# A change to a kernel

A Trainium2 kernel in Tile. Each change is traced through the code before it is run; then its result is given, and at the end why.

## The inputs

From the reference program:

~~~python
kernel_name = 'mk_cond_resid_d1_seqx_r2_c37050'
_drawn_inputs = setup_inputs
def setup_inputs(seed: int=0):
    np.random.seed(seed)
    _w = jnp.asarray
    def _rec_inputs():
        import jax
        import jax.numpy as jnp
        _rk = jax.random.key(seed)
        x = 7.22e-05 + 1 * jax.random.normal(jax.random.fold_in(_rk, 1), (8, 512, 1024), jnp.float32)
        _lenS = 512 - jax.random.randint(jax.random.fold_in(_rk, 7), (8,), 0, max(1, 512 // 4) + 1, jnp.int32)
        _lenS2 = 512 - jax.random.randint(jax.random.fold_in(_rk, 8), (8,), 0, max(1, 512 // 4) + 1, jnp.int32)
        cond_2048 = jax.random.bernoulli(jax.random.fold_in(_rk, 11), 0.5063, (8, 1024)).astype(jnp.float32)
        return (x, cond_2048)
    x, cond_2048 = _rec_inputs()
    def _L0_cond_setup():
        import jax, jax.numpy as jnp
        import numpy as np
        NH = 8
        NEG = -1e+30
        key = jax.random.key(seed)
        k1, k2, k3, k4 = jax.random.split(key, 4)
        B, D, T = (4, 512, 1024)
        x = jax.random.normal(k1, (B, D, T), dtype=jnp.float32)
        mask = jax.random.randint(k2, (B, T), 0, 2).astype(jnp.float32)
        lim = float(np.sqrt(6.0 / (D + D)))
        Wq = jax.random.uniform(k3, (D, D), dtype=jnp.float32, minval=-lim, maxval=lim)
        Wo = jax.random.uniform(k4, (D, D), dtype=jnp.float32, minval=-lim, maxval=lim)
        return {'x': x, 'mask': mask, 'Wq': Wq, 'Wo': Wo}
    _L0_cond_all = _L0_cond_setup()
    _L0_cond_in = {k: v for k, v in _L0_cond_all.items() if k in ('Wq', 'Wo')}
    del _L0_cond_all
    return {'x': x, 'cond_2048': cond_2048, 'L0_cond_Wq': _L0_cond_in['Wq'], 'L0_cond_Wo': _L0_cond_in['Wo']}
def setup_inputs(seed=0):
    import zlib
    import numpy as np
    out = dict(_drawn_inputs(seed))
    spreads = {}
    factors = {}
    for name, (base, spread) in spreads.items():
        noise = np.random.default_rng([zlib.crc32(name.encode()), seed]).standard_normal(out[name].shape)
        drawn = base * np.exp(spread * noise) if base else spread * noise
        out[name] = jnp.asarray(drawn.astype(out[name].dtype))
    for name, factor in factors.items():
        out[name] = (out[name] * factor).astype(out[name].dtype)
    return out
~~~

## The kernel

This version passes the check below. Parts that the changes do not touch are left out, as marked.

~~~python
import math
from collections import deque
from contextlib import ExitStack
import concourse.bass as bass
import concourse.tile as tile
from concourse import mybir
from concourse.masks import make_identity
from concourse._compat import with_exitstack
F32 = mybir.dt.float32
I32 = mybir.dt.int32
AF = mybir.ActivationFunctionType
ALU = mybir.AluOpType
AX = mybir.AxisListType
PSUM = bass.MemoryType.PSUM
DRAM = bass.MemoryType.DRAM
NH = 8
NEG = -1e30
BIG = 3.0e38
Q = 32
SHORT = 544
LONG = 576
TINY = 1e-26
@with_exitstack
def attention_of_all_tokens(ctx, tc, x, mask, out, ident, wqT, woT):
    nc = tc.nc
    B, D, T = x.shape
    P = 128
    DK = D // NH
    SCALE = 1.0 / math.sqrt(DK)
    ND = D // P
    NT = T // P
    NB = 512
    NN = T // NB
    G = NB // P
    A = P // Q
    sb = ctx.enter_context(tc.tile_pool(name="gsb", bufs=2))
    ps = ctx.enter_context(tc.tile_pool(name="gps", bufs=2, space=PSUM))
    dr = ctx.enter_context(tc.tile_pool(name="gdr", bufs=2, space=DRAM))
    def bank(name):
        return ps.tile([P, NB], F32, tag="t", name=name, bufs=4)
    xs, cqs, ncs, npens = {}, {}, {}, {}
    def load_batch(b):
        xs[b] = []
        for c in range(ND):
            xt = sb.tile([P, T], F32, tag="x", name=f"x_{b}_{c}", bufs=ND)
            nc.sync.dma_start(xt, x[b, c * P : (c + 1) * P, :])
            xs[b].append(xt)
    def load_mask(b):
        cq = sb.tile([P, NT], F32, tag="cq", name=f"cq_{b}")
        with nc.allow_non_contiguous_dma(reason="a column of the mask"):
            nc.sync.dma_start(cq, mask[b].rearrange("(t p) -> p t", p=P))
        n = sb.tile([P, NB], F32, tag="nc", name=f"nc_{b}")
# ... lines 53 to 58 left out
        npen = sb.tile([P, T], F32, tag="npen", name=f"npen_{b}")
# ... lines 60 to 63 left out
    def prep_tasks(b, pr):
        nm = f"{b}_{pr}"
        qT = sb.tile([P, T], F32, tag="qT", name=f"qT_{nm}", bufs=1)
        def project(n):
            cols = slice(n * NB, (n + 1) * NB)
            pq = bank(f"pq_{nm}_{n}")
            for dc in range(ND):
                nc.tensor.matmul(
                    pq,
                    wqT[:, dc, pr * P : (pr + 1) * P],
                    xs[b][dc][:, cols],
                    start=(dc == 0),
                    stop=(dc == ND - 1),
                )
            nc.scalar.copy(qT[:, cols], pq)
            if n < NN - 1:
                return
            for h in range(2):
                rows = slice(h * DK, (h + 1) * DK)
                q2 = sb.tile([P, T], F32, tag="q2", name=f"q2_{nm}_{h}", bufs=3)
                nc.sync.dma_start(q2[0:DK, :], qT[rows, :])
                nc.sync.dma_start(q2[DK:P, 0:NB], qT[rows, NB:T])
                nc.sync.dma_start(q2[DK:P, NB:T], qT[rows, 0:NB])
                k2 = sb.tile([P, NB], F32, tag="k2", name=f"k2_{nm}_{h}", bufs=3)
                nc.gpsimd.tensor_tensor(k2, q2[:, 0:NB], ncs[b], ALU.mult)
                q2s[b, pr, h], k2s[b, pr, h] = q2, k2
        def values():
            v = sb.tile([P, T], F32, tag="v", name=f"v_{nm}", bufs=1)
            nc.vector.transpose(
                v.rearrange("p (j b) -> p b j", j=Q), qT.rearrange("p (b j) -> p b j", j=Q)
            )
            vds[b, pr] = dr.tile([P, T], F32, tag="vd", name=f"vd_{nm}", bufs=3)
            nc.sync.dma_start(vds[b, pr], v)
        return [lambda n=n: project(n) for n in range(NN)] + [values]
    vds = {}
    def spread(b, pr, h):
        if (b, pr) not in vds:
            return
        v4 = sb.tile([P, DK, T // Q], F32, tag="v4", name=f"v4_{b}_{pr}_{h}", bufs=2)
        for a in range(A):
            nc.sync.dma_start(
                v4[a * Q : (a + 1) * Q, :, :].rearrange("i (d j) b -> i d (j b)", d=2),
                vds[b, pr][h * DK : (h + 1) * DK, :].rearrange("(d i) n -> i d n", i=Q),
            )
        v4s[b, pr, h] = v4
    es, rs, sums, ris, tes, rbs, cTs, avs = {}, {}, {}, {}, {}, {}, {}, {}
    def scores(u):
        b, pr, h, c = u
        nm = "%d_%d_%d_%d" % u
        q2, k2 = q2s[b, pr, h], k2s[b, pr, h]
        s = ps.tile([P, T], F32, tag="s", name=f"s_{nm}")
# ... lines 115 to 123 left out
        if c == 0:
            sums[b, pr, h] = sb.tile([P, NT], F32, tag="sum", name=f"sum_{nm}")
            rs[b, pr, h] = sb.tile([P, T // Q, NT, Q], F32, tag="r", name=f"r_{nm}")
        e = sb.tile([P, T], F32, tag="e", name=f"e_{nm}", bufs=3)
        least = sb.tile([P, 1], F32, tag="least", name=f"least_{nm}", bufs=4)
# ... lines 129 to 134 left out
        es[u] = e
    def turn(u):
        b, pr, h, c = u
        nc.vector.transpose(
            rs[b, pr, h][:, :, c, :], es.pop(u).rearrange("p (b j) -> p b j", j=Q)
        )
    def invert(head):
        ris[head] = sb.tile([P, NT], F32, tag="ri", name="ri_%d_%d_%d" % head)
        nc.vector.reciprocal(ris[head], sums.pop(head))
    def shares(head):
        b, pr, h = head
# ... lines 146 to 149 left out
        rt = sb.tile([NT, P], F32, tag="rt", name=f"rt_{nm}")
        nc.scalar.copy(rt, pt[:NT, :P])
        row = dr.tile([NT, P], F32, tag="row", name=f"row_{nm}")
        nc.sync.dma_start(row, rt)
        if h == 0:
            rbs[b, pr] = sb.tile([P, T], F32, tag="rb", name=f"rb_{nm}", bufs=1)
# ... lines 156 to 159 left out
    def attend(head, part):
        b, pr, h = head
# ... lines 162 to 180 left out
        if h == 0:
            tes[b, pr] = [
                sb.tile([P, NT, A, Q], F32, tag=f"te{m}", name=f"te{m}_{nm}", bufs=1)
                for m in range(2)
            ]
            cTs[b, pr] = [
                sb.tile([P, NB], F32, tag="cT", name=f"cT_{nm}_{n}", bufs=10) for n in range(NN)
# ... lines 188 to 207 left out
    def output(b, ec, n):
        nm = f"{b}_{ec}_{n}"
        cols = slice(n * NB, (n + 1) * NB)
        xr = sb.tile([P, NB], F32, tag="xr", name=f"xr_{nm}")
        nc.sync.dma_start(xr, x[b, ec * P : (ec + 1) * P, cols])
        po = bank(f"po_{nm}")
        for dc in range(ND):
            nc.tensor.matmul(
                po,
                woT[:, dc, ec * P : (ec + 1) * P],
                cTs[b, dc][n],
                start=(dc == 0),
                stop=(dc == ND - 1),
            )
        o = sb.tile([P, NB], F32, tag="o", name=f"o_{nm}")
        nc.scalar.copy(o, po)
        nc.gpsimd.tensor_tensor(o, o, xr, ALU.add)
        nc.scalar.dma_start(out[b, ec * P : (ec + 1) * P, cols], o)
# ... lines 226 to 270 left out
def attention_of_kept_tokens(ctx, tc, x, mask, wq, wo, out, ident, wqT, woT, verdict, flag):
    nc = tc.nc
    B, D, T = x.shape
    P = 128
    DK = D // NH
    SCALE = 1.0 / math.sqrt(DK)
    ND = D // P
    NT = T // P
    NB = 512
    NN = T // NB
    G = NB // P
    A = P // Q
    NQ = 4
    NC = -(-LONG // P)
    LAST = NC - 1
    LP = LAST * P
    W = NC * P
    assert LP < SHORT < LONG == LP + DK and DK == P // 2
    NK = KH = END = 0
    sizes, places = [], []
    def fit_to(n):
        nonlocal NK, KH, END
        NK, KH, END = n, n // 2, n - LP
        assert DK % END == 0
        sizes[:] = [P] * LAST + [END]
        places[:] = [slice(END + c * P, END + (c + 1) * P) for c in range(LAST)] + [slice(0, END)]
    sb = ctx.enter_context(tc.tile_pool(name="fsb", bufs=2))
    ps = ctx.enter_context(tc.tile_pool(name="fps", bufs=2, space=PSUM))
    dr = ctx.enter_context(tc.tile_pool(name="fdr", bufs=2, space=DRAM))
    keep = ctx.enter_context(tc.tile_pool(name="keep", bufs=1))
    count = keep.tile([P, LONG], F32, name="count")
    zero = keep.tile([1, D], F32, name="zero")
    quadrant = keep.tile([P, A], F32, name="quadrant")
    within = keep.tile([P, Q], F32, name="within")
    key = keep.tile([P, NC], F32, name="key")
    kept = keep.tile([P, B], F32, name="kept")
    origin = keep.tile([P, B, NT], I32, name="origin")
    placed = keep.tile([P, B, NT], F32, name="placed")
    block_origin = keep.tile([P, B, NT], I32, name="block_origin")
    pads = keep.tile([P, B, NC], F32, name="pads")
    pens = keep.tile([P, B, NC], F32, name="pens")
    low = keep.tile([P, 2, LAST], F32, name="low")
    lowest = keep.tile([P, DK], F32, name="lowest")
    sums = [keep.tile([P, 2, LAST], F32, name=f"sums_{i}") for i in range(2)]
    ends = [keep.tile([P, 2], F32, name=f"ends_{i}") for i in range(2)]
    rings = [keep.tile([P, W], F32, name=f"qT_{i}") for i in range(4)]
    lacks = keep.tile([P, B], F32, name="lacks")
    ris = [keep.tile([P, Q], F32, name=f"ris_{i}") for i in range(2)]
    homes = [keep.tile([B * NT, P], F32, name=f"home_{i}") for i in range(2)]
    seen = {}
    ranks = dr.tile([B * NT, P], F32, name="ranks", bufs=1)
    def bank(name):
        return ps.tile([P, NB], F32, tag="t", name=name, bufs=4)
    weights = {}
    xs, xbars, xmeans, xds, xins, xcs, parts, searches = {}, {}, {}, {}, {}, {}, {}, {}
    stores = [[], []]
    def load_batch(b, queue=None):
        features = x[b].rearrange("(p d) t -> d p t", d=ND)
        xs[b] = []
        for r in range(NN):
            xs[b].append(sb.tile([P, ND, NB], F32, tag="x", name=f"x_{b}_{r}", bufs=NN))
            for d in range(ND):
                (queue or nc.sync).dma_start(
                    xs[b][r][:, d, :], features[d][..., r * NB : (r + 1) * NB]
                )
    def queries_of(b):
        parts[b] = sb.tile([P, KH], F32, tag="part", name=f"part_{b}")
        for r in range(2):
            rows = slice(r * DK, (r + 1) * DK)
            nc.gpsimd.tensor_scalar(
                parts[b][rows, :],
                count[rows, r * KH : (r + 1) * KH],
                kept[rows, b : b + 1],
                None,
                ALU.is_lt,
            )
    def turn_first(i):
        r, at = divmod(i * P, NB)
        pt = bank(f"xt_0_{i}")
        for d in range(ND):
            nc.tensor.transpose(pt[:, d * P : (d + 1) * P], xs[0][r][:, d, at : at + P], ident)
        if i == 0:
            xds[0] = dr.tile([T + 1, D], F32, tag="xd_0", name="xd_0", bufs=1)
            nc.gpsimd.dma_start(xds[0][T : T + 1, :], zero)
        tag = "oc" if i < NC else "xin"
        xt = sb.tile([P, D], F32, tag=tag, name=f"xt_0_{i}", bufs=NC)
        nc.scalar.copy(
            xt.rearrange("p (a d f) -> p a d f", a=A, d=ND),
            pt.rearrange("p (d a f) -> p a d f", d=ND, a=A),
        )
        nc.gpsimd.dma_start(xds[0][i * P : (i + 1) * P, :], xt)
    def mean_first():
        xbars[0] = keep.tile([P, ND, NN], F32, name="xbar_0")
        for r in range(NN):
            nc.vector.tensor_reduce(xbars[0][:, :, r], xs[0][r], axis=AX.X, op=ALU.add)
    def turn(b, i):
        n = T // NQ
        r, at = divmod(i * n, NB)
        if i == 0:
            xds[b] = dr.tile([T + 1, D], F32, tag="xd", name=f"xd_{b}")
            nc.sync.dma_start(xds[b][T : T + 1, :], zero)
        xt = sb.tile([P, n // Q, P], F32, tag="xt", name=f"xt_{b}_{i}", bufs=2)
        nc.vector.transpose(
            xt.rearrange("p k (d f) -> p k d f", d=ND),
            xs[b][r][:, :, at : at + n].rearrange("p d (k t) -> p k d t", t=Q),
        )
        def store():
            for a in range(A):
                to = xds[b][i * n : (i + 1) * n, a * P : (a + 1) * P]
                nc.sync.dma_start(
                    to.rearrange("(k t) c -> t k c", t=Q), xt[a * Q : (a + 1) * Q, :, :]
                )
        stores[1].append(store)
    def add_features(b, i):
        r, d = divmod(i, ND)
        if i == 0:
            xbars[b] = sb.tile([P, ND, NN], F32, tag="xbar", name=f"xbar_{b}")
        junk = sb.tile([P, NB], F32, tag="junka", name=f"junka_{b}_{i}", bufs=1)
        nc.scalar.activation(junk, xs[b][r][:, d, :], AF.Copy, accum_out=xbars[b][:, d, r : r + 1])
    def mean_of(b):
        total = sb.tile([P, ND], F32, tag="total", name=f"total_{b}")
        nc.vector.tensor_tensor(total, xbars[b][:, :, 0], xbars[b][:, :, 1], ALU.add)
        xmeans[b] = sb.tile([P, ND, A], F32, tag="mean", name=f"mean_{b}")
        nc.vector.tensor_tensor(
            xmeans[b],
            total.unsqueeze(2).to_broadcast([P, ND, A]),
            quadrant.unsqueeze(1).to_broadcast([P, ND, A]),
            ALU.mult,
        )
    def place_ranks(b):
        rank = sb.tile([P, T], F32, tag="rank", name=f"rank_{b}", bufs=1)
        found = sb.tile([P, NC], F32, tag="found", name=f"found_{b}")
        if b:
            source = sb.tile([P, NC], I32, tag="source", name=f"source_{b}")
        else:
            source = keep.tile([P, NC], I32, name="source_0")
        searches[b] = rank, found, source
    def load_ranks(b, queue=None):
        place_ranks(b)
        (queue or nc.sync).dma_start(
            searches[b][0],
            ranks[b * NT : (b + 1) * NT, :].rearrange("c p -> (c p)").partition_broadcast(P),
        )
    def search(b, i):
        rank, found, source = searches[b]
        junk = sb.tile([P, T], F32, tag="junk", name=f"junk_{b}_{i}", bufs=1)
        col = slice(i, i + 1)
        n = T - i * P
        nc.vector.tensor_scalar(
            junk[:, :n], rank[:, i * P :], key[:, col], 0.0, ALU.is_le, ALU.add, accum_out=found[:, col]
        )
        nc.vector.tensor_scalar(
            source[:, col], found[:, col], float(i * P), float(T), ALU.add, ALU.min
        )
    def gather(b, i):
        n = sizes[i]
        if i == 0:
            xins[b] = []
        xin = sb.tile([P, D], F32, tag="xin", name=f"xin_{b}_{i}", bufs=NC)
        nc.gpsimd.indirect_dma_start(
            out=xin[:n, :],
            out_offset=None,
            in_=xds[b],
            in_offset=bass.IndirectOffsetOnAxis(ap=searches[b][2][:n, i : i + 1], axis=0),
        )
        xins[b].append(xin)
# ... lines 437 to 449 left out
    def put_mean(b):
        xcs[b] = sb.tile([P, ND, NK], F32, tag="xc", name=f"xc_{b}", bufs=1)
        pm = bank(f"mean_{b}")
        for d in range(ND):
            nc.tensor.matmul(
                pm[d * Q : (d + 1) * Q, :A], within, xmeans[b][:, d, :], start=True, stop=True
            )
        nc.scalar.mul(xcs[b][:, :, NK - 1], pm[:, :A], 1.0 / T)
    qTs, vs, tops, biases = {}, {}, {}, {}
    def project(pair, hf):
        b, pr = pair
        nm = f"{b}_{pr}"
        if hf == 0:
            qTs[pair] = rings[pr % 4]
        qT = qTs[pair]
        cols = slice(hf * KH, (hf + 1) * KH)
        pq = bank(f"pq_{nm}_{hf}")
        for d in range(ND):
            nc.tensor.matmul(
                pq[:, :KH],
                wqT[:, d, pr * P : (pr + 1) * P],
                xcs[b][:, d, cols],
                start=(d == 0),
                stop=(d == ND - 1),
            )
        n = KH - hf
        nc.scalar.copy(qT[:, hf * KH : hf * KH + n], pq[:, :n])
        if hf == 1:
            nc.scalar.copy(
                qT[:, NK:W].rearrange("p (r k) -> p r k", k=END),
                pq[:, KH - END : KH].unsqueeze(1).to_broadcast([P, (W - NK) // END, END]),
            )
    turned = {}
    def turn_values(pair):
        nm = "%d_%d" % pair
        qT = qTs[pair]
        turned[pair] = []
        for at, n in ((0, LAST), (LAST, 1)):
            pt = bank(f"v_{nm}_{at}")
            for i in range(n):
                c = at + i
                nc.tensor.transpose(
                    pt[:, i * P : (i + 1) * P], qT[:, c * P : (c + 1) * P], ident
                )
            turned[pair].append((at, n, pt))
    def copy_values(pair):
        v = sb.tile([P, NC, P], F32, tag="v", name="v_%d_%d" % pair, bufs=4)
        for at, n, pt in turned.pop(pair):
            nc.scalar.copy(
                v[:, at : at + n, :], pt[:, : n * P].rearrange("p (c d) -> p c d", d=P)
            )
        vs[pair] = v
    def values(pair):
        turn_values(pair)
        copy_values(pair)
    def lengths_of(pair):
        nm = "%d_%d" % pair
        sq = sb.tile([P, NC, P], F32, tag="sq", name=f"sq_{nm}", bufs=1)
        nc.scalar.activation(sq, vs[pair], AF.Square)
        lengths = sb.tile([P, 2 * NC], F32, tag="len", name=f"len_{nm}")
# ... lines 510 to 515 left out
        tops[pair] = sb.tile([P, 1], F32, tag="top", name=f"top_{nm}")
        nc.vector.tensor_reduce(tops[pair], lengths, axis=AX.X, op=ALU.max)
    def bias_of(pair):
        b, pr = pair
        pt = bank(f"top_{b}_{pr}")
        nc.tensor.transpose(pt[:, :P], tops.pop(pair).to_broadcast([P, P]), ident)
        m = sb.tile([P, 1], F32, tag="m", name=f"m_{b}_{pr}")
        nc.vector.tensor_reduce(m, pt[:, :P], axis=AX.X, op=ALU.max)
        nc.vector.tensor_scalar(m, m, -SCALE, None, ALU.mult)
        biases[pair] = sb.tile([P, NC], F32, tag="bias", name=f"bias_{b}_{pr}")
        nc.vector.tensor_scalar(biases[pair], pens[:, b, :], m, None, ALU.add)
    es, rbs, cTs, shares = {}, {}, {}, {}
    def scores(pair, c):
# ... lines 529 to 533 left out
        if c < LAST:
            e = sb.tile([P, 2, 2, KH], F32, tag="e", name=f"e_{nm}", bufs=6)
            ss = [ps.tile([P, 2, NB], F32, tag="s", name=f"s_{nm}_{h}") for h in range(2)]
# ... lines 537 to 554 left out
        else:
            e = sb.tile([P, 1, 2, KH], F32, tag="el", name=f"el_{nm}")
            s = ps.tile([P, 2, NB], F32, tag="s", name=f"s_{nm}")
# ... lines 558 to 564 left out
            share = sb.tile([P, LAST], F32, tag="share", name=f"share_{nm}")
# ... lines 566 to 568 left out
    def add_ends(pair):
        b, pr = pair
        e = es[pair, LAST]
        for h in range(2):
            junk = sb.tile([P, T], F32, tag="junk", name=f"junk_{b}_{pr}_{h}", bufs=1)
            nc.vector.tensor_tensor_reduce(
                junk[:, :KH], e[:, 0, h, :], parts[b], 1.0, 0.0, ALU.mult, ALU.add, ends[pr % 2][:, h : h + 1]
            )
    def weigh(pair, av, c, hf, first, last):
        v, e = vs[pair], es[pair, c]
        for h in range(2):
            head = slice(h * DK, (h + 1) * DK)
            keys = slice(0, P) if c < LAST else slice(hf * DK, (hf + 1) * DK)
            nc.tensor.matmul(
                av[head, :KH],
                v[keys, c, head],
                e[keys, hf if c < LAST else 0, h, :],
                start=(c == first),
                stop=(c == last),
            )
    avs = {}
    def attend_short(pair):
        nm = "%d_%d" % pair
        avs[pair] = [bank(f"av_{nm}_{hf}") for hf in range(2)]
        cTs[pair] = sb.tile([P, NK], F32, tag="cT", name=f"cT_{nm}", bufs=ND + 3)
        for hf in range(2):
            weigh(pair, avs[pair][hf], LAST, hf, LAST, LAST - 1)
    def attend_half(pair, hf):
        av = avs[pair][hf]
        for c in range(LAST):
            weigh(pair, av, c, hf, LAST, LAST - 1)
        nc.scalar.copy(cTs[pair][:, hf * KH : (hf + 1) * KH], av[:, :KH])
    def attend_last(pair):
        nm = "%d_%d" % pair
        inv = inverses(pair)
        cTs[pair] = sb.tile([P, NK], F32, tag="cT", name=f"cT_{nm}", bufs=ND + 3)
# ... lines 605 to 614 left out
    def spread(pair, inv):
        rb = rbs[pair] = sb.tile([P, W], F32, tag="rb", name="rb_%d_%d" % pair)
        for at, n in ((0, LAST), (LAST, 1)):
# ... lines 618 to 629 left out
        b, pr = pair
# ... lines 631 to 642 left out
    def invert(pair):
        b, pr = pair
        inverses(pair)
        ri = ris[pr % 2]
        rt = sb.tile([P, Q], F32, tag="rt", name=f"rt_{b}_{pr}")
        nc.vector.transpose(rt, ri)
        row = dr.tile([2, NC, A, Q], F32, tag="row", name=f"row_{b}_{pr}")
# ... lines 650 to 653 left out
        rb = sb.tile([P, W], F32, tag="rb", name=f"rb_{b}_{pr}")
# ... lines 655 to 660 left out
    def sum_last(pair):
        rb = rbs[pair]
        end = rb[:, LP : LP + DK]
        nc.vector.tensor_tensor(end, end, rb[:, LP + DK : W], ALU.add)
        nc.vector.tensor_tensor(lowest, lowest, end, ALU.min)
        nc.vector.tensor_scalar(end, end, TINY, None, ALU.max)
        nc.vector.reciprocal(end, end)
    def contexts(pair):
        sum_last(pair)
        cT, rb = cTs[pair], rbs.pop(pair)
        nc.vector.tensor_tensor(cT, cT, rb[:, :NK], ALU.mult)
        nc.vector.tensor_copy(cT[:, NK - 1 : NK], qTs.pop(pair)[:, W - 1 : W])
    ods, gs, xrs = {}, {}, {}
    copies = []
    def output(b, i, wait=False):
        n = sizes[i]
        if i == 0:
            ods[b] = dr.tile([NK, D], F32, tag="od", name=f"od_{b}")
        po = bank(f"po_{b}_{i}")
        parts = P // n
        w = D // parts
        for pr in range(ND):
            for k in range(parts):
                nc.tensor.matmul(
                    po[k * n : (k + 1) * n, :w],
                    cTs[b, pr][:, i * P : i * P + n],
                    woT[:, pr, k * w : (k + 1) * w],
                    start=(pr == 0),
                    stop=(pr == ND - 1),
                )
        def copy():
            oc = sb.tile([P, D], F32, tag="oc", name=f"oc_{b}_{i}", bufs=NC)
            nc.scalar.copy(oc[:, :w], po[:, :w])
            for k in range(parts):
                nc.gpsimd.dma_start(
                    ods[b][places[i], k * w : (k + 1) * w], oc[k * n : (k + 1) * n, :w]
                )
        if wait:
            copies.append(copy)
        else:
            copy()
    partials = {}
    def begin_output(b, i):
        n = sizes[i]
        po = bank(f"pa_{b}_{i}")
        for pr in range(ND - 1):
# ... lines 707 to 713 left out
        pa = sb.tile([P, D], F32, tag="xin", name=f"pa_{b}_{i}", bufs=NC)
        nc.scalar.copy(pa[:n, :], po[:n, :])
        partials[i] = pa
    def end_output(b, i):
        n = sizes[i]
        if i == 0:
            ods[b] = dr.tile([NK, D], F32, tag="od", name=f"od_{b}")
# ... lines 721 to 728 left out
        oc = sb.tile([P, D], F32, tag="oc", name=f"oc_{b}_{i}", bufs=NC)
        nc.vector.tensor_tensor(oc[:n, :], po[:n, :], partials[i][:n, :], ALU.add)
        nc.sync.dma_start(ods[b][places[i], :], oc[:n, :])
    def place_blocks(half):
        for a in range(half * A // 2, (half + 1) * A // 2):
            for j in range(A):
                nc.vector.tensor_copy(
                    block_origin[a * Q : (a + 1) * Q, :, j::A],
                    placed[j * Q : (j + 1) * Q, :, a * (NT // A) : (a + 1) * (NT // A)],
                )
    def in_blocks(t):
        return t.rearrange("(k f) (a n) -> a f k n", f=Q, a=A)
    def load_rest(b):
        xr = sb.tile([P, D // Q, T // A], F32, tag="xr", name=f"xr_{b}", bufs=1)
        for a in range(A):
            nc.sync.dma_start(xr[a * Q : (a + 1) * Q, :, :], in_blocks(x[b])[a])
        xrs[b] = xr
    def finish_blocks(b, i):
        o = sb.tile([P, D // Q, Q], F32, tag="o", name=f"o_{b}_{i}", bufs=2)
        nc.vector.transpose(o.rearrange("p k t -> p (k t)"), gs[b, i])
        xr = xrs[b]
        to = xr[:, :, i * Q : (i + 1) * Q]
        nc.vector.tensor_tensor(to, o, to, ALU.add)
        n = NT if b + 2 < B else G
        if (i + 1) % n == 0:
            cols = slice((i + 1 - n) * Q, (i + 1) * Q)
            def store():
                for a in range(A):
                    nc.sync.dma_start(
                        in_blocks(out[b])[a][:, :, cols], xr[a * Q : (a + 1) * Q, :, cols]
                    )
            stores[0].append(store)
    def fetch_last(b):
        for i in range(NT):
            tag, bufs = ("xin", NC) if i < NC else ("g", NT)
            g = sb.tile([P, D], F32, tag=tag, name=f"g_{b}_{i}", bufs=bufs)
            rows = min(NK, END + (i + 1) * P)
            nc.gpsimd.indirect_dma_start(
                out=g,
                out_offset=None,
                in_=ods[b][0:rows, :],
                in_offset=bass.IndirectOffsetOnAxis(ap=origin[:, b, i : i + 1], axis=0),
            )
            gs[b, i] = g
    def keep_step(pair, c):
        step = sb.tile([1, 1], F32, tag="step", name="step_%d_%d_%d" % (*pair, c))
        nc.gpsimd.tensor_copy(step, es[pair, c][0:1, 0, 0, 0:1])
    def fetch(b, i):
        g = sb.tile([P, D], F32, tag="g", name=f"g_{b}_{i}", bufs=NT)
        nc.gpsimd.indirect_dma_start(
            out=g,
            out_offset=None,
            in_=ods[b],
            in_offset=bass.IndirectOffsetOnAxis(ap=block_origin[:, b, i : i + 1], axis=0),
        )
        gs[b, i] = g
    def finish_tokens(b, i):
        r, at = divmod(i * P, NB)
        xr = xs[b][r][:, :, at : at + P]
        pt = bank(f"o_{b}_{i}")
        for d in range(ND):
            nc.tensor.transpose(pt[:, d * P : (d + 1) * P], gs[b, i][:, d::ND], ident)
        nc.vector.tensor_tensor(xr, pt.rearrange("p (d t) -> p d t", d=ND), xr, ALU.add)
        nc.scalar.dma_start(
            out[b, :, i * P : (i + 1) * P].rearrange("(p d) t -> p d t", d=ND), xr
        )
    def issue_stores():
        for store in stores[1]:
            store()
        stores[1] = stores[0]
        stores[0] = []
    pairs = [(b, pr) for b in range(B) for pr in range(ND)]
    def slots_of(p):
        b, pr = pairs[p]
        todo = [[] for _ in range(NC)]
        before = pairs[p - 1] if 0 < p < len(pairs) - 1 else None
# ... lines 805 to 818 left out
        late = p == 2
# ... lines 820 to 849 left out
    def load_weights(w, nm, queue=None):
        ws = []
        for e in range(ND):
            t = sb.tile([P, D], F32, tag="g", name=f"{nm}_{e}", bufs=NT)
            (queue or nc.sync).dma_start(t, w[e * P : (e + 1) * P, :])
            ws.append(t)
        return ws
    def order_columns(w, nm):
        ws = []
        for e in range(ND):
            t = sb.tile([P, D], F32, tag="g", name=f"{nm}_in_order_{e}", bufs=NT)
            nc.scalar.copy(
                t.rearrange("p (a d f) -> p a d f", a=A, d=ND),
                w[e].rearrange("p (a f d) -> p a d f", a=A, d=ND),
            )
            ws.append(t)
        return ws
    def turn_weights(wT, nm, d):
        pt = bank(f"{nm}_t{d}")
        for e in range(ND):
            nc.tensor.transpose(
                pt[:, e * P : (e + 1) * P], weights[nm][e][:, d * P : (d + 1) * P], ident
            )
        nc.scalar.copy(wT[:, d, :], pt)
    def early():
        BC = B * NT
        mrow = keep.tile([BC, P], F32, name="mrow")
# ... lines 877 to 880 left out
        ones = keep.tile([P, P], F32, name="ones")
        nc.gpsimd.memset(ones, 1.0)
        upto = keep.tile([P, P], F32, name="upto")
        before = keep.tile([BC, B, NT], F32, name="before")
        same = keep.tile([BC, B], F32, name="same")
        def where(t, src, pattern, op, base, mult):
            nc.gpsimd.affine_select(
                t, src, pattern=pattern, compare_op=op, fill=0.0, base=base, channel_multiplier=mult
            )
# ... lines 890 to 912 left out
        totals = keep.tile([BC, 2], F32, name="totals")
        spread = keep.tile([BC, 2, P], F32, name="spread")
        odd = keep.tile([BC, P], F32, name="odd")
# ... lines 916 to 922 left out
        mcol = keep.tile([P, BC], F32, name="mcol")
        nc.scalar.copy(mcol, pt[:, :BC])
        pr = bank("rank_t")
# ... lines 926 to 932 left out
        rank = keep.tile([BC, P], F32, name="rank_row")
# ... lines 934 to 937 left out
        for r in range(NN):
# ... lines 939 to 949 left out
            if r == 0:
                for i in range(NT):
                    turn_first(i)
        nc.vector.tensor_scalar(key[DK:P, LAST:NC], key[DK:P, LAST:NC], float(-DK), None, ALU.add)
        nc.vector.tensor_copy(kept, pk[:, 0:B])
        most = keep.tile([P, 2], F32, name="most")
        nc.vector.tensor_scalar(most[:, 1:2], pk[:, B : B + 1], float(T), None, ALU.mult)
        nc.vector.tensor_reduce(most[:, 0:1], kept, axis=AX.X, op=ALU.max)
        nc.vector.tensor_tensor(most[:, 0:1], most[:, 0:1], most[:, 1:2], ALU.add)
        nc.vector.tensor_scalar(verdict, most[:, 0:1], float(2 * T), None, ALU.min)
        nc.vector.memset(low, 1.0)
        nc.vector.memset(lowest, 1.0)
        nc.vector.memset(flag, 1)
        for b in range(B):
            nc.vector.tensor_scalar(pads[:, b, :], key, kept[:, b : b + 1], None, ALU.is_ge)
        nc.vector.tensor_scalar(pens, pads, NEG, None, ALU.mult)
        mean_first()
        for i in range(NC):
            search(0, i)
    def place_all():
        BC = B * NT
        mrow, rank = seen["mrow"], seen["rank"]
        home, wrap = homes
        nc.vector.tensor_scalar(home, rank, float(-NK), None, ALU.add)
        nc.vector.tensor_tensor(home, home, mrow, ALU.mult)
        nc.vector.tensor_scalar(home, home, float(NK - 1 + END), None, ALU.add)
        nc.vector.tensor_scalar(wrap, home, float(NK), float(-NK), ALU.is_ge, ALU.mult)
        nc.vector.tensor_tensor(home, home, wrap, ALU.add)
    def turn_places():
        BC = B * NT
        pt = bank("home_t")
        nc.tensor.transpose(pt[:, :BC], homes[0], ident[:BC, :BC])
        nc.vector.tensor_copy(placed, pt[:, :BC].rearrange("p (b c) -> p b c", c=NT))
        nc.vector.tensor_copy(origin, placed)
    def late(n):
        fit_to(n)
        nc.vector.tensor_scalar(lacks, kept, float(-NK), None, ALU.add)
        weights["wq"] = order_columns(load_weights(wq, "wq"), "wq")
        mean_of(0)
# ... lines 989 to 991 left out
        for qT in rings:
            nc.gpsimd.memset(qT[:, NK - 1 : NK], 0.0)
        load_batch(1, nc.gpsimd)
        load_ranks(1, nc.gpsimd)
        put_mean(0)
        for i in range(NC):
            collect(0, i)
            if i < ND:
                turn_weights(wqT, "wq", i)
        weights["wo"] = load_weights(wo, "wo", nc.gpsimd)
        for hf in range(2):
            project(pairs[0], hf)
# ... lines 1004 to 1008 left out
        TURN = [(0, 0), (0, 1), (0, 3), (1, 0)]
        TURN_LATER = [(0, 2), (0, 4), (1, 0), (1, 1)]
        FEATURES = {(r, k): (r * G + k - 1, *((r * G + 3,) if k == 3 else ())) for r in range(NN) for k in (1, 2, 3)}
        SEARCH = {(2, 1): (0,), (2, 2): (1,), (2, 3): (2,), (2, 4): (3,), (3, 0): (4,)}
        LATER = {(1, 1): (0,), (1, 2): (1,), (1, 3): (2, 3), (1, 4): (4,)}
        GATHER = {(1, 3): (0, 1), (1, 4): (2, 3, 4)}
        GATHER_LATER = {(1, 4): (0, 1, 2), (2, 0): (3,), (2, 1): (4,)}
        FETCH = {
# ... lines 1017 to 1025 left out
        FINISH = {
# ... lines 1027 to 1034 left out
        FETCH_SOON = {**FETCH, (1, 3): (6,), (1, 4): (7,), (2, 0): (), (2, 1): ()}
        FINISH_SOON = {**FINISH, (1, 4): (6, 7), (2, 2): (), (2, 3): ()}
        FETCH_LAST = {(2, k): (k,) for k in range(NC)} | {(3, k): (NC + k,) for k in range(NT - NC)}
        FINISH_LAST = {(3, 2): (0, 1), (3, 3): (2, 3), (3, 4): (4,)}
        for p, pair in enumerate(pairs):
            b, pr = pair
            before = pairs[p - 1] if p else None
            todo = slots_of(p)
            for k, c in enumerate(order):
                scores(pair, c)
                if k == (4 if p == ND - 1 else 3) and p + 1 < len(pairs):
                    bias_of(pairs[p + 1])
                if k == 0 and p + 1 < len(pairs) and pairs[p + 1] in turned:
                    copy_values(pairs[p + 1])
                if k == 0:
                    for copy in copies:
                        copy()
                    copies.clear()
                if k == 1:
                    add_ends(pair)
                if k == 0 and before:
                    if p + 1 < len(pairs):
                        invert(before)
                    else:
                        inv = inverses(before)
                if p + 1 == len(pairs):
                    if k == 1:
                        spread(before, inv)
                        contexts(before)
                elif k == 4 and before:
                    contexts(before)
                if b + 1 < B:
                    at = TURN if b else TURN_LATER
                    if (pr, k) in at:
                        turn(b + 1, at.index((pr, k)))
                    for i in FEATURES.get((pr, k), ()):
                        add_features(b + 1, i)
                    if pr == 1 and k == 4:
                        mean_of(b + 1)
                    for i in () if b else LATER.get((pr, k), ()):
                        search(b + 1, i)
                    if pr == 0 and k == 1:
                        queries_of(b + 1)
                    for i in (GATHER if b else GATHER_LATER).get((pr, k), ()):
                        keep_step(pair, c)
                        gather(b + 1, i)
                if b + 2 < B:
                    if pr == 3 and k == 0:
                        load_batch(b + 2)
                    if pr == 1 and k == 4:
                        load_ranks(b + 2)
                    for i in SEARCH.get((pr, k), ()):
                        search(b + 2, i)
                if (pr, k) == ((3, 4) if b + 1 < B else (2, 4)) and b > 0:
                    load_rest(b - 1)
                if b > 1:
                    for i in (FETCH if b + 1 < B else FETCH_SOON).get((pr, k), ()):
                        keep_step(pair, c)
                        fetch(b - 2, i)
                if b + 1 == B:
                    for i in FETCH_LAST.get((pr, k), ()):
                        keep_step(pair, c)
                        fetch(b - 1, i)
                if p == 0 and k == 1:
                    place_all()
                if p == 1 and k == 4:
                    turn_places()
                if p == ND - 1 and k < 2:
                    place_blocks(k)
                if b > 1:
                    for i in (FINISH if b + 1 < B else FINISH_SOON).get((pr, k), ()):
                        finish_blocks(b - 2, i)
                if b + 1 == B:
                    for i in FINISH_LAST.get((pr, k), ()):
                        finish_blocks(b - 1, i)
                for task in todo[k]:
                    task()
                issue_stores()
            if p + 2 == len(pairs):
# ... lines 1114 to 1123 left out
        worst = sb.tile([P, 2], F32, tag="worst", name="worst")
# ... lines 1125 to 1131 left out
        one = sb.tile([1, 1], F32, tag="one", name="one")
# ... lines 1133 to 1141 left out
def turn_all_weights(ctx, tc, weights, ident):
    nc = tc.nc
    P, ND, D = weights[0][1].shape
    sb = ctx.enter_context(tc.tile_pool(name="wsb", bufs=2 * ND))
    ps = ctx.enter_context(tc.tile_pool(name="wps", bufs=2, space=PSUM))
    for k, (w, wT) in enumerate(weights):
        rows = []
        for e in range(ND):
            t = sb.tile([P, D], F32, tag="w", name=f"w_{k}_{e}")
            nc.sync.dma_start(t, w[e * P : (e + 1) * P, :])
            rows.append(t)
        for d in range(ND):
            pt = ps.tile([P, D], F32, tag="wt", name=f"wt_{k}_{d}")
            for e in range(ND):
                nc.tensor.transpose(
                    pt[:, e * P : (e + 1) * P], rows[e][:, d * P : (d + 1) * P], ident
                )
            nc.scalar.copy(wT[:, d, :], pt)
# ... lines 1160 to 1168 left out
):
    nc = tc.nc
    B, D, T = x.shape
    P = 128
    ND = D // P
    const = ctx.enter_context(tc.tile_pool(name="const", bufs=1))
    ident = const.tile([P, P], F32, name="ident")
    wqT = const.tile([P, ND, D], F32, name="wqT")
    woT = const.tile([P, ND, D], F32, name="woT")
    verdict = const.tile([P, 1], I32, name="verdict")
    flag = const.tile([1, 1], I32, name="flag")
    with ExitStack() as pools:
        early, late = attention_of_kept_tokens(
            pools, tc, x, mask, wq, wo, out, ident, wqT, woT, verdict, flag
        )
        with tc.manual_schedule():
            early()
        fit = nc.values_load(verdict[0:1, 0:1], min_val=0, max_val=2 * T)
        with tc.If(fit < SHORT) as short:
            with tc.manual_schedule():
                late(SHORT)
        with short.Else():
            with tc.If(fit < LONG):
                with tc.manual_schedule():
                    late(LONG)
    again = nc.values_load(flag[0:1, 0:1], min_val=0, max_val=1)
    with tc.If(again > 0):
        turn_all_weights(tc, [(wq, wqT), (wo, woT)], ident)
        attention_of_all_tokens(tc, x, mask, out, ident, wqT, woT)
_INS = ['x', 'cond_2048', 'L0_cond_Wq', 'L0_cond_Wo']
_OUTS = [((8, 512, 1024), 'float32')]
def kernel(**inputs):
    import numpy as _np
    import concourse.bacc as _bacc
    import concourse.tile as _tile
    from concourse import mybir as _mybir
    from concourse.bass_utils import run_bass_kernel_spmd as _run
    nc = _bacc.Bacc("TRN2", target_bir_lowering=False, num_devices=1)
    arrays, args = {}, []
    for name in _INS:
        a = _np.ascontiguousarray(inputs[name])
        arrays[f"in_{name}_dram"] = a
        args.append(nc.dram_tensor(f"in_{name}_dram", a.shape, _mybir.dt.from_np(a.dtype), kind="ExternalInput").ap())
    for i, (shape, dtype) in enumerate(_OUTS):
        dt = _mybir.dt.from_np(_np.dtype(dtype))
        args.append(nc.dram_tensor(f"out_{i}_dram", shape, dt, kind="ExternalOutput").ap())
# ... lines 1215 to 1220 left out
~~~

## The check

Each version is built for the chip and then run in the instruction-level simulator with its race detector on. The run must end, and the outputs must be finite and agree with the reference within bounds. A version can fail by a data race, a semaphore race, a deadlock, NaN or inf, wrong values, a read of memory that it has not written, or a refusal by the build. The simulator fills memory that was never written with NaN and refuses most reads of bytes that still belong to an earlier tile. Tile gives a tile its slot at its first write; tiles of one tag take their slots in the order in which the code first writes them, while other ready work may be reordered; a deadlock over slots is found when the kernel is built. The race detector takes semaphore waits and drains, with what follows from them, as order. Queue order serves between TensorE's matmuls and transposes, except in the row-tile case below; on another engine it does not order a compute instruction's write after an earlier compute instruction's read, whatever the distance. It also counts as data races, when nothing orders them, two engines on one PSUM bank and 32-partition quadrant, reads included; two matmuls from different row tiles of one tiling mode into one bank and quadrant; and two Pool instructions in which different Q7 cores both read or both write the same 16 partitions, the cores being counted from each operand's start partition. A wait on an engine's compute instruction covers its earlier compute instructions. Most reads of SBUF or PSUM bytes last written under another tensor's name are refused, padding included.

## Change 1, to the kernel above

~~~diff
--- before.py
+++ after.py
@@ -324,15 +324,19 @@
     weights = {}
     xs, xbars, xmeans, xds, xins, xcs, parts, searches = {}, {}, {}, {}, {}, {}, {}, {}
     stores = [[], []]
+    def load_piece(b, i, queue=None):
+        r, d = divmod(i, ND)
+        if i == 0:
+            xs[b] = []
+        if d == 0:
+            xs[b].append(sb.tile([P, ND, NB], F32, tag="x", name=f"x_{b}_{r}", bufs=NN))
+        (queue or nc.sync).dma_start(
+            xs[b][r][:, d, :],
+            x[b].rearrange("(p d) t -> d p t", d=ND)[d][..., r * NB : (r + 1) * NB],
+        )
     def load_batch(b, queue=None):
-        features = x[b].rearrange("(p d) t -> d p t", d=ND)
-        xs[b] = []
-        for r in range(NN):
-            xs[b].append(sb.tile([P, ND, NB], F32, tag="x", name=f"x_{b}_{r}", bufs=NN))
-            for d in range(ND):
-                (queue or nc.sync).dma_start(
-                    xs[b][r][:, d, :], features[d][..., r * NB : (r + 1) * NB]
-                )
+        for i in range(NN * ND):
+            load_piece(b, i, queue)
     def queries_of(b):
         parts[b] = sb.tile([P, KH], F32, tag="part", name=f"part_{b}")
         for r in range(2):
@@ -351,14 +355,14 @@
             nc.tensor.transpose(pt[:, d * P : (d + 1) * P], xs[0][r][:, d, at : at + P], ident)
         if i == 0:
             xds[0] = dr.tile([T + 1, D], F32, tag="xd_0", name="xd_0", bufs=1)
-            nc.gpsimd.dma_start(xds[0][T : T + 1, :], zero)
+            nc.sync.dma_start(xds[0][T : T + 1, :], zero)
         tag = "oc" if i < NC else "xin"
         xt = sb.tile([P, D], F32, tag=tag, name=f"xt_0_{i}", bufs=NC)
         nc.scalar.copy(
             xt.rearrange("p (a d f) -> p a d f", a=A, d=ND),
             pt.rearrange("p (d a f) -> p a d f", d=ND, a=A),
         )
-        nc.gpsimd.dma_start(xds[0][i * P : (i + 1) * P, :], xt)
+        nc.sync.dma_start(xds[0][i * P : (i + 1) * P, :], xt)
     def mean_first():
         xbars[0] = keep.tile([P, ND, NN], F32, name="xbar_0")
         for r in range(NN):
@@ -671,7 +675,7 @@
         nc.vector.tensor_tensor(cT, cT, rb[:, :NK], ALU.mult)
         nc.vector.tensor_copy(cT[:, NK - 1 : NK], qTs.pop(pair)[:, W - 1 : W])
     ods, gs, xrs = {}, {}, {}
-    copies = []
+    copies, rests = [], deque()
     def output(b, i, wait=False):
         n = sizes[i]
         if i == 0:
@@ -738,11 +742,10 @@
                 )
     def in_blocks(t):
         return t.rearrange("(k f) (a n) -> a f k n", f=Q, a=A)
-    def load_rest(b):
-        xr = sb.tile([P, D // Q, T // A], F32, tag="xr", name=f"xr_{b}", bufs=1)
-        for a in range(A):
-            nc.sync.dma_start(xr[a * Q : (a + 1) * Q, :, :], in_blocks(x[b])[a])
-        xrs[b] = xr
+    def load_rest(b, a):
+        if a == 0:
+            xrs[b] = sb.tile([P, D // Q, T // A], F32, tag="xr", name=f"xr_{b}", bufs=1)
+        nc.sync.dma_start(xrs[b][a * Q : (a + 1) * Q, :, :], in_blocks(x[b])[a])
     def finish_blocks(b, i):
         o = sb.tile([P, D // Q, Q], F32, tag="o", name=f"o_{b}_{i}", bufs=2)
         nc.vector.transpose(o.rearrange("p k t -> p (k t)"), gs[b, i])
@@ -752,12 +755,15 @@
         n = NT if b + 2 < B else G
         if (i + 1) % n == 0:
             cols = slice((i + 1 - n) * Q, (i + 1) * Q)
-            def store():
-                for a in range(A):
-                    nc.sync.dma_start(
-                        in_blocks(out[b])[a][:, :, cols], xr[a * Q : (a + 1) * Q, :, cols]
-                    )
-            stores[0].append(store)
+            def store(a):
+                nc.sync.dma_start(
+                    in_blocks(out[b])[a][:, :, cols], xr[a * Q : (a + 1) * Q, :, cols]
+                )
+            for a in range(A):
+                if n == NT:
+                    rests.append(lambda a=a: store(a))
+                else:
+                    stores[0].append(lambda a=a: store(a))
     def fetch_last(b):
         for i in range(NT):
             tag, bufs = ("xin", NC) if i < NC else ("g", NT)
@@ -966,6 +972,7 @@
         mean_first()
         for i in range(NC):
             search(0, i)
+        mean_of(0)
     def place_all():
         BC = B * NT
         mrow, rank = seen["mrow"], seen["rank"]
@@ -984,8 +991,7 @@
     def late(n):
         fit_to(n)
         nc.vector.tensor_scalar(lacks, kept, float(-NK), None, ALU.add)
-        weights["wq"] = order_columns(load_weights(wq, "wq"), "wq")
-        mean_of(0)
+        weights["wq"] = order_columns(load_weights(wq, "wq", nc.gpsimd), "wq")
         for i in range(NC):
             gather(0, i)
         queries_of(0)
@@ -1006,7 +1012,8 @@
         project(pairs[1], 0)
         order = [LAST, *range(LAST)]
         bias_of(pairs[0])
-        TURN = [(0, 0), (0, 1), (0, 3), (1, 0)]
+        TURN = [(3, 1), (3, 3), (0, 0), (0, 2)]
+        LOAD = {(1, 3): (0, 1), (1, 4): (2, 3), (2, 0): (4,), (2, 1): (5,), (2, 2): (6,), (2, 3): (7,)}
         TURN_LATER = [(0, 2), (0, 4), (1, 0), (1, 1)]
         FEATURES = {(r, k): (r * G + k - 1, *((r * G + 3,) if k == 3 else ())) for r in range(NN) for k in (1, 2, 3)}
         SEARCH = {(2, 1): (0,), (2, 2): (1,), (2, 3): (2,), (2, 4): (3,), (3, 0): (4,)}
@@ -1065,7 +1072,7 @@
                     contexts(before)
                 if b + 1 < B:
                     at = TURN if b else TURN_LATER
-                    if (pr, k) in at:
+                    if pr < 2 and (pr, k) in at:
                         turn(b + 1, at.index((pr, k)))
                     for i in FEATURES.get((pr, k), ()):
                         add_features(b + 1, i)
@@ -1079,14 +1086,20 @@
                         keep_step(pair, c)
                         gather(b + 1, i)
                 if b + 2 < B:
-                    if pr == 3 and k == 0:
-                        load_batch(b + 2)
+                    if pr == 3 and (pr, k) in TURN:
+                        turn(b + 2, TURN.index((pr, k)))
+                    for i in LOAD.get((pr, k), ()):
+                        load_piece(b + 2, i)
                     if pr == 1 and k == 4:
                         load_ranks(b + 2)
                     for i in SEARCH.get((pr, k), ()):
                         search(b + 2, i)
-                if (pr, k) == ((3, 4) if b + 1 < B else (2, 4)) and b > 0:
-                    load_rest(b - 1)
+                if b > 1 and (pr, k) == (0, 0):
+                    load_rest(b - 2, A - 1)
+                if b > 0 and pr == (3 if b + 1 < B else 2) and k > 1:
+                    load_rest(b - 1, k - 2)
+                if b + 1 == B and (pr, k) == (3, 0):
+                    load_rest(b - 1, A - 1)
                 if b > 1:
                     for i in (FETCH if b + 1 < B else FETCH_SOON).get((pr, k), ()):
                         keep_step(pair, c)
@@ -1110,6 +1123,8 @@
                 for task in todo[k]:
                     task()
                 issue_stores()
+                if rests:
+                    rests.popleft()()
             if p + 2 == len(pairs):
                 attend_short(pair)
                 for hf in range(2):
@@ -1184,13 +1199,13 @@
         with tc.manual_schedule():
             early()
         fit = nc.values_load(verdict[0:1, 0:1], min_val=0, max_val=2 * T)
-        with tc.If(fit < SHORT) as short:
-            with tc.manual_schedule():
-                late(SHORT)
-        with short.Else():
+        with tc.If(fit > SHORT - 1) as over:
             with tc.If(fit < LONG):
                 with tc.manual_schedule():
                     late(LONG)
+        with over.Else():
+            with tc.manual_schedule():
+                late(SHORT)
     again = nc.values_load(flag[0:1, 0:1], min_val=0, max_val=1)
     with tc.If(again > 0):
         turn_all_weights(tc, [(wq, wqT), (wo, woT)], ident)
~~~

### Trace

**Step 1. The hunks, in order.**
- `load_batch` becomes a loop over `load_piece(b, i)`; pool tag `x`, `bufs=NN` = 2.
- `turn_first` sends its `xds[0]` stores on `nc.sync` instead of `nc.gpsimd`.
- `rests` is added as a deque.
- `load_rest(b, a)` loads one quarter; tag `xr`, `bufs=1`.
- `finish_blocks` queues four stores, in `rests` when `n == NT`, otherwise in `stores[0]`.
- `mean_of(0)` moves from `late` to the end of `early`; tags `total` and `mean`, pool default `bufs=2`.
- The `wq` load moves to the gpsimd queue.
- `TURN` moves two turns a batch earlier; `LOAD` spreads the x loads.
- The step loop changes its guards, load calls and the pop of `rests`.
- The `If` is inverted, so `late(LONG)` is traced before `late(SHORT)`.

**Step 2. Pieces of x.** With ND = 4, piece 0 creates the r = 0 tile and piece 4 the r = 1 tile. In batch b, pieces 0 and 1 of b+2 come at (1,3), and piece 4 at (2,0). Their slots belonged to `xs[b+1]`. Are all its readers earlier? `FEATURES` at (1,3) is (6, 7), traced before `load_piece` in that step. Turns of b+1 end at (0,2), or at (1,1) when b = 0. `finish_tokens` also uses `xs`; its call lies in unseen lines, but in batches 6 and 7 nothing loads x any more because of `if b + 2 < B`. The slots close on the order of those lines.

**Step 3. Turns.** For b = 0, `TURN_LATER` gives turn(1, 0..3); (3,1) and (3,3) give turn(2,0) and turn(2,1). In batch 1, (0,0) and (0,2) have indices 2 and 3, so turn(2,2) and turn(2,3) follow. In batch 5, turn(7,0) and turn(7,1) come, and batch 6 finishes them. The last x piece comes at (2,3), before (3,1). For b > 0 the gathers of `xds[b]` were in batch b-1. `GATHER` starts at (1,3), after the last turn store at (0,2). Every row of `xds` is written once, before its gather.

**Step 4. Queues of `turn_first` and `load_weights`.** The operands are F32 on both sides with no cast and no transpose, so sync is legal. `gather(0, i)` on gpsimd now reads DRAM written through another queue. Tile tracks the tile `xds[0]` and emits the wait, so queue order is not needed.

**Step 5. `mean_of(0)` in `early`.** It reads `xbars[0]` from `mean_first()`, called just before. `quadrant` is filled in lines left out. It writes `xmeans[0]`, `tag="mean"`, in `sb` with `bufs=2`. Who reads it? `put_mean(0)` does, inside `late`. `late` is traced twice, once per branch, and formerly each trace made its own mean_0. Now one tile serves both traces.

Question: does that tile keep its slot until the second trace? In `late(LONG)`, traced first, `put_mean(0)` reads mean_0. Batch 0 at (1,4) calls `mean_of(1)`, which takes the second slot. Batch 1 at (1,4) calls `mean_of(2)`, whose first write needs a slot of tag `mean`. But `xmeans[0]` has another reader later in the code: `put_mean(0)` in `late(SHORT)`, in the `Else`. A release depends on all accessors, so mean_0 cannot be released before that matmul. The matmul lies in a block after the one that holds mean_2, and instructions of an `If` block cannot be interleaved with those outside it. So if mean_2 had to take mean_0's slot, it would wait for a release that can only come after mean_2's block. Nothing breaks that cycle.

The other data carried from `early` confirm the care needed: `source_0` is in `keep`, where no later tile takes its slot. `mean_0` has no such special case.

**Step 6. Other tiles crossing the branches.** `total_0` is read only inside `mean_of(0)`. `xds[0]` has its own tag `xd_0`. `rank_0` and `found_0` are read only by `search(0, i)` in `early`. `xs[0]` is used by `turn_first` and `mean_first` there. Among the printed lines, only mean_0 crosses into both branches from a rotating tag.

**Step 7. `load_rest` against `rests`.** For a steady batch, `FINISH` is partly left out, so its last step is not read. For batch 7 the line is printed: `FINISH_SOON` has `(1, 4): (6, 7)`. There `finish_blocks(5, 7)` has n = NT, since 5 + 2 < 8, and appends four stores of xr_5 to `rests`. One is popped at the end of each step: a = 0 at (1,4), 1 at (2,0), 2 at (2,1), 3 at (2,2). But `load_rest(6, 0)` runs earlier within (2,2), as `pr == 2 and k > 1`, and first writes xr_6. With `bufs=1` it needs xr_5 released, while xr_5's last store follows it in the code, on the same sync queue. In code order, which `manual_schedule` suggests, the load waits for a store behind it. Were ready work moved ahead, the store could pass the load, so this cycle is less certain than that of step 5. Before the change the stores went out at (2,0) and the load at (2,4).

**Step 8. The quarters themselves.** Quarters 0, 1 and 2 of `xrs[b-1]` load at (3,2), (3,3) and (3,4), and quarter 3 at (0,0) of the next batch under `b > 1`. In batch 7 quarter 3 of `xrs[6]` comes at (3,0), before `FINISH_LAST` at (3,2). All partitions are written before the read in `finish_blocks` there.

**Step 9. The `If`.** `fit > SHORT - 1` is the complement of `fit < SHORT` for integers, and `over.Else()` directly follows its `If`. The choice of branch is unchanged; only the trace order differs. Step 5 does not depend on which branch is traced first.

**Step 10. Forecast.** Two slot cycles were found. The `mean` tag's cycle is met first and holds on every schedule, since a block boundary separates mean_2 from mean_0's last reader; the `xr` cycle in batch 7 comes later. No wrong index or unordered access was found in the printed lines. The build should report a deadlock over slots.

Verdict before the run: it deadlocks (chance of passing: 6 in 100).

### Result

The version deadlocked.

~~~text
DeadlockException: Deadlock detected!
Tile xr_6_6342 (needed by I-6343, InstDMACopy from kernel.py::748) is waiting for a slot of tag 'xr' of pool 'fsb' (bufs=1); all of that tag's slots are held by xr_5_5800.
If the tiles on a line above must be live at the same time, raise bufs= for their tag or give some of them another tag.
  line 1230, in kernel: with _tile.TileContext(nc) as tc:
~~~

## Trying a fix

Step 7 found this: xr_6_6342, needed by I-6343 at line 748, is the first quarter loaded by `load_rest(6, 0)` at (2,2). The one slot of tag 'xr' is held by xr_5_5800, whose fourth store leaves `rests` only at the end of that step.

~~~diff
--- before.py
+++ after.py
@@ -1015,4 +1015,5 @@
         TURN = [(3, 1), (3, 3), (0, 0), (0, 2)]
         LOAD = {(1, 3): (0, 1), (1, 4): (2, 3), (2, 0): (4,), (2, 1): (5,), (2, 2): (6,), (2, 3): (7,)}
+        REST_LAST = [(2, 3), (2, 4), (3, 0), (3, 1)]
         TURN_LATER = [(0, 2), (0, 4), (1, 0), (1, 1)]
         FEATURES = {(r, k): (r * G + k - 1, *((r * G + 3,) if k == 3 else ())) for r in range(NN) for k in (1, 2, 3)}
@@ -1097,8 +1098,8 @@
                 if b > 1 and (pr, k) == (0, 0):
                     load_rest(b - 2, A - 1)
-                if b > 0 and pr == (3 if b + 1 < B else 2) and k > 1:
+                if 0 < b < B - 1 and pr == 3 and k > 1:
                     load_rest(b - 1, k - 2)
-                if b + 1 == B and (pr, k) == (3, 0):
-                    load_rest(b - 1, A - 1)
+                if b + 1 == B and (pr, k) in REST_LAST:
+                    load_rest(b - 1, REST_LAST.index((pr, k)))
                 if b > 1:
                     for i in (FETCH if b + 1 < B else FETCH_SOON).get((pr, k), ()):
~~~

All four stores of xr_5 are traced by the end of (2,2), so the load at (2,3) waits only for earlier work. The four quarters of xr_6 end at (3,1), before `FINISH_LAST` reads them at (3,2). No space is added. The `mean` cycle of step 5 is absent from the message, though mean_2 comes before xr_6; it, or another fault in left-out lines, could still show. Chance of passing: 77 in 100.

The patched version passed the check.

The run confirms that loading xr_6 from (2,3) to (3,1) removes the slot cycle; the patched version was not run on a chip. The patch cures the fault for the check. It gives up one step of lead for each quarter of xr_6. Popping two entries of `rests` per step in batch 7 would be another place to mend. The forecast's doubt about `mean` came to nothing. In batch 7 `rests` is empty before (1,4): even if `finish_blocks(4, 7)` came in the last step of batch 6, its four stores would be gone by (0,2). For batches 2 to 6 the patch rests on left-out `FINISH` lines, which decide whether the stores have left before the next load at (3,2); the passing build shows no slot deadlock there.

## Why change 1 failed

The rule, from the code and the message: with one buffer, a tile's first write must be able to come after the last access of the tile before it, and where the code's order is kept it must stand after that access in the code. Before the change, `issue_stores` sent all four stores at (2,0), and `load_rest` ran only at (2,4). That the store cannot be moved ahead of the load likely follows from `tc.manual_schedule()`.

On a chip. The build stops while the instructions are being ordered, so no program exists and nothing reaches a chip.

The trace in hindsight. Step 7 decided it, but step 10 put a wrong cause first.

Step 5, "Nothing breaks that cycle", is false: the patched version keeps `mean_of(0)` in `early` and both `late` traces, and builds. mean_0 need not be released across the branches: tag `mean` has two slots, and mean_2 can take that of mean_1.

Step 7, "less certain than that of step 5", is false: its cycle is the reported one. Step 10, "The `mean` tag's cycle is met first and holds on every schedule", is false likewise; the message names tag `xr`.

Step 7 rested on the printed `FINISH_SOON`, and rightly left the partly hidden `FINISH` alone. Its open doubt about moving the store ahead is settled by the message.

To carry over. When stores of a one-buffer tile are spread over later steps through a queue, count the step of the last pop and check that the next tile's first write comes after it, with the last batch's own tables counted separately.
